# A change to a kernel

A Trainium2 kernel in raw Bass. Each change is traced through the code before it is run; then its result is given, and at the end why.

## The reference

~~~python
import numpy as np
import jax
import jax.numpy as jnp
def _softmax(x, axis=-1):
    return jax.nn.softmax(x, axis=axis)
def _gelu(x):
    return jax.nn.gelu(x, approximate=True)
def _silu(x):
    return jax.nn.silu(x)
def _sigmoid(x):
    return jax.nn.sigmoid(x)
def _layernorm(x, axis=-1, eps=1e-05):
    m = jnp.mean(x, axis=axis, keepdims=True)
    v = jnp.var(x, axis=axis, keepdims=True)
    return (x - m) / jnp.sqrt(v + eps)
def _scatter_add(tgt, idx, src, axis=0):
    return tgt.at[idx].add(src)
def _segment_sum(src, seg, n):
    return jax.ops.segment_sum(src, seg, n)
kernel_name = 'mk_vit_tower_cls_d1_tok_img768_r4_3d304e'
def setup_inputs(seed: int=0):
    np.random.seed(seed)
    _w = jnp.asarray
    def _rec_inputs():
        import jax
        import jax.numpy as jnp
        _rk = jax.random.key(seed)
        x = 7.57192e-06 + 1.00007 * jax.random.normal(jax.random.fold_in(_rk, 1), (128, 224, 224, 3), jnp.float32)
        cls_tok = 0.02 * jax.random.normal(jax.random.fold_in(_rk, 5), (1, 1, 192), jnp.float32)
        return (x, cls_tok)
    x, cls_tok = _rec_inputs()
    def _L0_tok_setup():
        import jax, jax.numpy as jnp
        import numpy as np
        IMG = 224
        P = 16
        HP = P // 2
        D = 192
        C_IN = 3
        B = 64
        def _crop_shift_pad(images, oh, ow):
            th = IMG - HP
            tw = IMG - HP
            out = jnp.zeros_like(images)
            return out.at[:, oh:oh + th, ow:ow + tw, :].set(images[:, oh:oh + th, ow:ow + tw, :])
        key = jax.random.key(seed)
        k1, k2 = jax.random.split(key, 2)
        images = jax.random.normal(k1, (B, IMG, IMG, C_IN), dtype=jnp.float32)
        pvs = P * P * C_IN * 5
        W = jax.random.normal(k2, (pvs, D), dtype=jnp.float32) * 0.02
        b = jnp.zeros((D,), dtype=jnp.float32)
        return {'images': images, 'W': W, 'b': b}
    _L0_tok_all = _L0_tok_setup()
    _L0_tok_in = {k: v for k, v in _L0_tok_all.items() if k in ('W', 'b')}
    del _L0_tok_all
    def _L0_attn_setup():
        import jax, jax.numpy as jnp
        import numpy as np
        B, T, D = (2, 1024, 192)
        H, HD = (6, D // 6)
        key = jax.random.key(seed)
        ks = jax.random.split(key, 8)
        s = 0.02
        return {'x': jax.random.normal(ks[0], (B, T, D), dtype=jnp.float32), 'Wq': jax.random.normal(ks[1], (D, D), dtype=jnp.float32) * s, 'Wk': jax.random.normal(ks[2], (D, D), dtype=jnp.float32) * s, 'Wv': jax.random.normal(ks[3], (D, D), dtype=jnp.float32) * s, 'Wo': jax.random.normal(ks[4], (D, D), dtype=jnp.float32) * s, 'anchor_w': jax.random.normal(ks[5], (H, HD, 6), dtype=jnp.float32) * s, 'anchors': jnp.sign(jax.random.normal(ks[6], (H, 6), dtype=jnp.float32)), 'lam': jnp.full((H,), 0.1, dtype=jnp.float32)}
    _L0_attn_all = _L0_attn_setup()
    _L0_attn_in = {k: v for k, v in _L0_attn_all.items() if k in ('Wq', 'Wk', 'Wv', 'Wo', 'anchor_w', 'anchors', 'lam')}
    del _L0_attn_all
    def _L0_ffn_setup():
        import jax, jax.numpy as jnp
        import numpy as np
        ACT_SCALE = 0.02
        W_SCALE = 0.01
        EFF_SCALE = ACT_SCALE * W_SCALE
        B, S, D, M = (8, 1024, 192, 192)
        key = jax.random.key(seed)
        kx, kw, kb = jax.random.split(key, 3)
        x = jax.random.normal(kx, (B, S, D), dtype=jnp.float32)
        weight_t = jax.random.randint(kw, (D, M), -128, 128, dtype=jnp.int32).astype(jnp.int8)
        bias = jax.random.normal(kb, (M,), dtype=jnp.float32)
        return {'x': x, 'weight_t': weight_t, 'bias': bias}
    _L0_ffn_all = _L0_ffn_setup()
    _L0_ffn_in = {k: v for k, v in _L0_ffn_all.items() if k in ('weight_t', 'bias')}
    del _L0_ffn_all
    return {'x': x, 'cls_tok': cls_tok, 'L0_tok_W': _L0_tok_in['W'], 'L0_tok_b': _L0_tok_in['b'], 'L0_attn_Wq': _L0_attn_in['Wq'], 'L0_attn_Wk': _L0_attn_in['Wk'], 'L0_attn_Wv': _L0_attn_in['Wv'], 'L0_attn_Wo': _L0_attn_in['Wo'], 'L0_attn_anchor_w': _L0_attn_in['anchor_w'], 'L0_attn_anchors': _L0_attn_in['anchors'], 'L0_attn_lam': _L0_attn_in['lam'], 'L0_ffn_weight_t': _L0_ffn_in['weight_t'], 'L0_ffn_bias': _L0_ffn_in['bias']}
def reference(x, cls_tok, L0_tok_W, L0_tok_b, L0_attn_Wq, L0_attn_Wk, L0_attn_Wv, L0_attn_Wo, L0_attn_anchor_w, L0_attn_anchors, L0_attn_lam, L0_ffn_weight_t, L0_ffn_bias):
    import jax
    import jax.numpy as jnp
    def _L0_tok_ref(images, W, b):
        import jax, jax.numpy as jnp
        import numpy as np
        IMG = 224
        P = 16
        HP = P // 2
        D = 192
        C_IN = 3
        B = 64
        def _crop_shift_pad(images, oh, ow):
            th = IMG - HP
            tw = IMG - HP
            out = jnp.zeros_like(images)
            return out.at[:, oh:oh + th, ow:ow + tw, :].set(images[:, oh:oh + th, ow:ow + tw, :])
        offsets = [(0, 0), (HP, 0), (0, HP), (HP, HP)]
        concat = jnp.concatenate([images] + [_crop_shift_pad(images, oh, ow) for oh, ow in offsets], axis=-1)
        Bn, _, _, C = concat.shape
        g = IMG // P
        x = concat.reshape(Bn, g, P, g, P, C)
        x = x.transpose(0, 1, 3, 2, 4, 5).reshape(Bn, g * g, P * P * C)
        return x @ W + b
    def _L0_attn_ref(x, Wq, Wk, Wv, Wo, anchor_w, anchors, lam):
        import jax, jax.numpy as jnp
        import numpy as np
        B, T, D = (2, 1024, 192)
        H, HD = (6, D // 6)
        b, t, d = x.shape
        scale = HD ** (-0.5)
        q = (x @ Wq.T).reshape(b, t, H, HD).transpose(0, 2, 1, 3)
        k = (x @ Wk.T).reshape(b, t, H, HD).transpose(0, 2, 1, 3)
        v = (x @ Wv.T).reshape(b, t, H, HD).transpose(0, 2, 1, 3)
        scores = jnp.einsum('bhqd,bhkd->bhqk', q, k) * scale
        anchor_h = jnp.einsum('hde,he->hd', anchor_w, anchors)
        anchor_sim = jnp.einsum('bhtd,hd->bht', q, anchor_h)
        scores = scores + (lam[None, :, None] * anchor_sim)[..., None]
        attn = jax.nn.softmax(scores, axis=-1)
        out = jnp.einsum('bhqk,bhkd->bhqd', attn, v)
        out = out.transpose(0, 2, 1, 3).reshape(b, t, d)
        return out @ Wo.T
    def _L0_ffn_ref(x, weight_t, bias):
        import jax, jax.numpy as jnp
        import numpy as np
        ACT_SCALE = 0.02
        W_SCALE = 0.01
        EFF_SCALE = ACT_SCALE * W_SCALE
        B, S, D, M = (8, 1024, 192, 192)
        orig_shape = x.shape
        x_flat = x.reshape(-1, orig_shape[-1])
        x_int8 = jnp.clip(jnp.round(x_flat / ACT_SCALE), -128, 127).astype(jnp.int8)
        acc_i32 = jnp.matmul(x_int8, weight_t, preferred_element_type=jnp.int32)
        out = acc_i32.astype(jnp.float32) * jnp.float32(EFF_SCALE) + bias
        return out.reshape(orig_shape[:-1] + (M,))
    h = _L0_tok_ref(x, L0_tok_W, L0_tok_b)
    h = jnp.concatenate([jnp.broadcast_to(cls_tok, (h.shape[0], 1, h.shape[2])), h], axis=1)
    h = h + _L0_attn_ref(_layernorm(h, axis=-1), L0_attn_Wq, L0_attn_Wk, L0_attn_Wv, L0_attn_Wo, L0_attn_anchor_w, L0_attn_anchors, L0_attn_lam)
    h = h + _L0_ffn_ref(_layernorm(h, axis=-1), L0_ffn_weight_t, L0_ffn_bias)
    return h
_drawn_inputs = setup_inputs
def setup_inputs(seed=0):
    import zlib
    import numpy as np
    out = dict(_drawn_inputs(seed))
    spreads = {'L0_tok_b': (0.0, 0.1), 'L0_attn_lam': (0.10000000149011612, 0.6)}
    factors = {'L0_attn_Wq': 8.0, 'L0_attn_Wk': 8.0, 'L0_attn_anchor_w': 8.0, 'L0_attn_anchors': 8.0}
    for name, (base, spread) in spreads.items():
        noise = np.random.default_rng([zlib.crc32(name.encode()), seed]).standard_normal(out[name].shape)
        drawn = base * np.exp(spread * noise) if base else spread * noise
        out[name] = jnp.asarray(drawn.astype(out[name].dtype))
    for name, factor in factors.items():
        out[name] = (out[name] * factor).astype(out[name].dtype)
    return out
~~~

## The kernel

This version passes the check below. Parts that the changes do not touch are left out, as marked.

~~~python
from contextlib import ExitStack
import concourse.bass as bass
from concourse import mybir
F32 = mybir.dt.float32
F32R = mybir.dt.float32r
BF16 = mybir.dt.bfloat16
I8 = mybir.dt.int8
ALU = mybir.AluOpType
ACT = mybir.ActivationFunctionType
AX_X = mybir.AxisListType.X
B, IMG, CH = 128, 224, 3
PT = 16
G = IMG // PT
HR = PT // 2
D = 192
H, HD = 6, 32
HG = H // 2
NTOK = G * G + 1
TP = NTOK + 1
TC = TP // 2
DC = D // 2
DA = 128
DB = D - DA
# ... lines 24 to 30 left out
LN_EPS = 1e-5
SCALE = HD ** -0.5
# ... lines 33 to 37 left out
Q, K, V, O = range(4)
RAW_ORDER = (1, 3, 0, 2, 4)
EARLY = 8
class At:
    def __init__(self, k, r, mod):
        self.k, self.r, self.mod = k, r, mod
    def plus(self, j):
        return At(self.k, self.r + j, self.mod)
# ... lines 46 to 52 left out
    def slot(self):
# ... lines 54 to 58 left out
    def pair(self):
# ... lines 60 to 62 left out
    def within(self, count):
        return not self.fixed or 0 <= self.n < count
    def reuses(self, slots):
        return not self.fixed or self.n >= slots
    def count(self, per, more):
        return self.k * (self.mod * per) + (self.r * per + more)
# ... lines 69 to 72 left out
def vit_block(nc, x, cls_tok, tok_w, tok_b, wq, wk, wv, wo, anchor_w, anchors, lam, ffn_w, ffn_b, out):
# ... lines 74 to 76 left out
    with ExitStack() as ctx:
        def sb(name, shape, dt=F32, where=ctx):
            return where.enter_context(nc.sbuf_tensor(name, shape, dt))
        def sem(name):
            return ctx.enter_context(nc.semaphore(name))
        banks = [ctx.enter_context(nc.psum_tensor(f"bank{i}", [128, 512], F32)) for i in range(4)]
        s_pair = ctx.enter_context(nc.psum_tensor("s_pair", [128, 2, 512], F32))
        o_bank = ctx.enter_context(nc.psum_tensor("o_bank", [128, 2, 512], F32))
# ... lines 85 to 93 left out
        minus_half = sb("minus_half", [128, 16])
# ... lines 95 to 102 left out
def norm_factors(nc, link, st, v, half):
    link(nc.gpsimd.tensor_tensor(v[0], st[:, :, 1], st[:, :, 4], ALU.add))
    link(nc.gpsimd.tensor_tensor(v[1], st[:, :, 1], st[:, :, 4], ALU.subtract))
    link(nc.gpsimd.tensor_tensor(v[2], st[:, :, 2], st[:, :, 5], ALU.add))
    link(nc.gpsimd.tensor_tensor(v[3], v[1], v[1], ALU.mult))
    link(nc.gpsimd.tensor_scalar(v[4], v[2], 1.0 / D, LN_EPS, ALU.mult, ALU.add))
    link(nc.gpsimd.tensor_scalar(v[5], v[3], 0.25, 0.0, ALU.mult, ALU.add))
# ... lines 110 to 125 stand in the diff
        s[n] for n in ("ctx", "tokens", "sb", "sem", "banks", "ident", "wa_hi", "wa_lo", "wb", "wb_rest", "wo_hi",
                       "wo_lo", "ffn_w_bf", "ffn_bias", "minus_half", "h_dram", "xn_dram", "x_rows"))
    h_t, xn_t, stats, ln = (s[n] for n in ("h_t", "xn_t", "stats", "ln"))
    e_t = sb("e_t", [128, 3, 3, 2, 3, D], F32, tokens)
# ... lines 130 to 146 left out
    bias = slice(DB, DB + 1)
# ... lines 148 to 171 left out
    passed = sem("passed")
# ... lines 173 to 192 left out
    def parts(i, src, dst):
        if i not in (Q, K):
            return ((src, dst[:, i, :]),)
        first, q_shared, k_shared, last = by_block(dst[:, Q:K + 1, :])
# ... lines 197 to 199 left out
    def k_bias_to(ap):
        first, q_shared, k_shared, last = by_block(ap[:, Q:K + 1, :])
# ... lines 202 to 216 left out
    def rows(eng, step):
        for t in range(2):
            step(At(0, t, 2))
        with eng.Fori(1, G // 2 - 1) as k:
            for r in range(2):
                step(At(k, r, 2))
        for t in range(G - 2, G):
            step(At(0, t, 2))
# ... lines 225 to 229 left out
    with nc.Block() as block:
# ... lines 231 to 328 left out
        def _(dve):
            def add(out, a, b):
# ... lines 331 to 334 left out
            def low(dst, src, hi, i):
                if i == K:
                    ins = nc.vector.scalar_tensor_tensor(out=dst, in0=src, scalar=SCALE, in1=hi.bitcast(F32),
                                                         op0=ALU.mult, op1=ALU.subtract)
                else:
                    ins = nc.vector.tensor_tensor(dst, src, hi.bitcast(F32), ALU.subtract)
# ... lines 341 to 417 left out
            def step(t):
                for j in range(G):
# ... lines 420 to 448 left out
                    if t.fixed and t.n == G - 2:
# ... lines 450 to 459 left out
                        if j == 12:
                            nc.vector.tensor_copy(wb_rest[0:DB, :, :], wb[0:DB, :, :].bitcast(F32)).then_inc(prep, 1)
# ... lines 462 to 466 left out
        def _(pool):
# ... lines 468 to 471 left out
            pool.memset(minus_half[:], -0.5).then_inc(ident_made, 1)
# ... lines 473 to 479 left out
            nc.gpsimd.tensor_tensor(left, w0, w2, ALU.add).then_inc(bottom_made, 1)
            nc.gpsimd.tensor_tensor(right[:, :, 1:3, :], w0[:, :, 1:3, :], w4[:, :, 1:3, :], ALU.add).then_inc(bottom_made, 1)
            for i, (pair, mask) in enumerate(((w4, m_left), (w2, m_right))):
                nc.gpsimd.tensor_scalar(pairs[lower, i, :, 1, :], pair[:, :, 1, :], mask[lower, 0:1], None,
                                        ALU.mult).then_inc(bottom_made, 1)
            pool.wait_ge(bottom_made, 4)
            nc.gpsimd.tensor_tensor(full, left, w4, ALU.add).then_inc(bottom_made, 1)
# ... lines 487 to 492 left out
            pool.dma_start(h_t[:, 0, G, :], s["cls_tok"][0, 0:1, :].broadcast_to([B, D])).then_inc(cls_landed, 16)
            pool.wait_ge(zeros_made, 1)
            pool.dma_start(h_dram[:, NTOK, :], h_t[:, 1, G, :]).then_inc(pads_stored, 16)
            pool.dma_start(xn_dram[:, NTOK, :], h_t[:, 1, G, :]).then_inc(pads_stored, 16)
            def step(t):
                first = t.fixed and t.n == 0
                last = t.fixed and t.n == G - 1
                T = G + 1 if first else EARLY if last else G
# ... lines 501 to 505 left out
                st = stats[:, p, 0:T, :]
                v = [ln[:, p, i, 0:T] for i in range(8)]
                at = [0]
                def link(ins):
                    at[0] += 1
                    ins.then_inc(ln_step, 1)
                    pool.wait_ge(ln_step, t.count(LN_PER, at[0]))
                    pool.sem_inc(passed, 1)
                norm_factors(nc, link, st, v, minus_half[:, 0:T])
                if not first:
                    pool.wait_ge(xn_stored, t.count(16, 16))
                    pool.sem_inc(passed, 1)
# ... lines 518 to 522 left out
                pool.sem_inc(passed, 1)
# ... lines 524 to 530 left out
def build_attention(nc, s):
    (ctx, attention, sb, sem, banks, ident, wa_hi, wa_lo, wb, wb_rest, wo_hi, wo_lo, ffn_w_bf, ffn_bias, minus_half,
     h_dram, xn_dram, out) = (
        s[n] for n in ("ctx", "attention", "sb", "sem", "banks", "ident", "wa_hi", "wa_lo", "wb", "wb_rest", "wo_hi",
                       "wo_lo", "ffn_w_bf", "ffn_bias", "minus_half", "h_dram", "xn_dram", "out"))
    h_t, xn_t, stats, ln, o_bank, s_pair = (s[n] for n in ("h_t", "xn_t", "stats", "ln", "o_bank", "s_pair"))
    pads_stored, cls_landed, h_stored, xn_stored, early_stored = s["tokens_stored"]
    NS, NP, NX = 2, 3, 3
# ... lines 539 to 545 stand in the diff
        return sb(name, shape, dt, attention)
    xn_in = tile("xn_in", [TC, NX, 2, DA + 2 * DB])
    x_hi = tile("x_hi", [DA, NP, 2, 2, TP], F32R)
    x_lo = tile("x_lo", [DA, NP, 2, 2, TP], F32R)
    qk_hi = tile("qk_hi", [BLOCK, 3, 2 * TP], F32R)
    qk_lo = tile("qk_lo", [BLOCK, 3, 2 * TP], F32R)
    st = tile("st", [DA, NP, 2 * H, 2, TP], F32R)
    q_st, k_st = st[:, :, 0:H, :, :], st[:, :, H:2 * H, :, :]
    vals = tile("vals", [TC, NS, 2, H, HD])
    ones = tile("ones", [TC, HD])
    neg_max = tile("neg_max", [TC, NS, 2, H])
    max_parts = tile("max_parts", [TC, NS, 2, 2 * H], F32R)
    max_rows = tile("max_rows", [2 * H, NS, TP], F32R)
# ... lines 559 to 566 stand in the diff
    rough = tile("rough", [DA, 2, TP])
    att_t = tile("att_t", [DA, 2, TP])
    a_mix = tile("a_mix", [DA, NS, 2, TP], F32R)
    a_lo = tile("a_lo", [DA, NS, TP], F32R)
# ... lines 571 to 578 stand in the diff
    T_BANK, MISC = banks[0], banks[1:4]
    O_ROWS, SUM_ROWS = o_bank[:, 0, :], o_bank[:, 1, :]
    FIRST, REST = slice(0, TP), slice(TP, 2 * TP)
    def wide(bank, parts):
        return bank[0:parts, 0:2 * TP].rearrange("p (a n) -> p a n", a=2)
    def rows(bank):
        return bank[0:TC, 0:2 * D].rearrange("p (a n) -> p a n", a=2)
    xn_landed = [sem(f"xn_landed{i}") for i in range(MOD)]
    h_landed = [sem(f"h_landed{i}") for i in range(MOD)]
    stacked = [sem(f"stacked{i}") for i in range(NP)]
    first_stacked = sem("first_stacked")
    max_landed = [sem(f"max_landed{i}") for i in range(MOD)]
    y_stored = [sem(f"y_stored{i}") for i in range(MOD)]
    consts = sem("consts")
    ones_made = sem("ones_made")
    rows_made = sem("rows_made")
# ... lines 595 to 598 left out
    xt_done, qk_done, vp_done, scored, mt_done = map(sem, ("xt_done", "qk_done", "vp_done", "scored", "mt_done"))
    st_done, av_done, sums_done, op_done, qt_done, ff_done = map(sem, (
        "st_done", "av_done", "sums_done", "op_done", "qt_done", "ff_done"))
    xhi_done, qkhi_done, v_done, exp_done, mrow_done, log_done, near_done, ahi_done, qxt_done = map(sem, (
# ... lines 603 to 614 stand in the diff
        assert first % MOD == last % MOD == 0
        for i in range(-5, first):
            step(At(0, i, MOD))
        with eng.Fori(first // MOD, last // MOD) as k:
            for r in range(MOD):
# ... lines 620 to 628 left out
    def stack_one(eng, image, block, copy, src):
        eng.dma_start(st[stack_rows(copy), 0, 4 * block:4 * block + 4, image, :].bitcast(F32),
                      src[:, block, image * TP:(image + 1) * TP].bitcast(F32))\
            .then_inc(stacked[0] if image else first_stacked, 16)
    def store_max_rows(eng, a):
        eng.wait_ge(mrow_done, a.count(1, 1))
        eng.dma_start(q_st[MAX_HI:MAX_LO + 1:4, a.pair, :, a.two, :].bitcast(F32), max_rows[:, a.two, :].bitcast(F32))\
            .then_inc(max_landed[a.slot], 16)
    def turned_into(f):
        return MISC[0] if f.fixed and f.n == 1 else MISC[2]
    with nc.Block() as block:
        @block.sync
        def _(sp):
# ... lines 642 to 647 stand in the diff
                by_chunk = xn_dram[n.n].rearrange("(c p) d -> p c d", p=TC)
                sp.dma_start(xn_in[:, n.slot % NX, :, 0:D], by_chunk).then_inc(xn_landed[n.slot], 16)
                sp.dma_start(xn_in[:, n.slot % NX, :, D:DA + 2 * DB], by_chunk[:, :, DA:D]).then_inc(xn_landed[n.slot], 16)
            def step(i):
                f, p, a, c, k, ahead = i.plus(5), pair_of(i), i.plus(1), i.plus(-1), i.plus(-5), i.plus(7)
# ... lines 653 to 665 left out
                if c.within(B):
                    if c.reuses(NS):
                        sp.wait_ge(h1_done, c.count(1, 1 - NS))
                    sp.dma_start(h_in[:, c.two, :, :], h_dram[c.n].rearrange("(c p) d -> p c d", p=TC))\
                        .then_inc(h_landed[c.slot], 16)
                if ahead.within(B):
                    load_xn(ahead)
                if leads(p) and odd:
                    sp.wait_ge(queries_made, NP)
                    sp.wait_ge(ones_made, NP)
                    sp.wait_ge(qkhi_done, p.pair_count(3, 1))
                    stack_one(sp, 0, 0, 0, qk_hi)
                    stack_one(sp, 0, 0, 1, qk_hi)
# ... lines 679 to 684 stand in the diff
                    stack_one(sp, 0, 2, 0, qk_lo)
                    stack_one(sp, 1, 0, 0, qk_hi)
                    stack_one(sp, 1, 0, 1, qk_hi)
# ... lines 688 to 692 left out
                if k.within(B):
                    sp.wait_ge(y_done, k.count(1, 1))
                    sp.dma_start(out[k.n, 0:TC, :], y[:, k.two, 0, :]).then_inc(y_stored[k.slot], 16)
                    sp.dma_start(out[k.n, TC:NTOK, :], y[0:NTOK - TC, k.two, 1, :]).then_inc(y_stored[k.slot], 16)
                if usual and odd:
                    sp.wait_ge(qkhi_done, p.pair_count(3, 2))
                    stack(p, 1, 0, qk_hi)
                    stack(p, 1, 2, qk_hi)
                    sp.wait_ge(qklo_done, p.pair_count(3, 1))
# ... lines 702 to 707 stand in the diff
            sp.wait_ge(last_row_xn, G - EARLY)
            sp.dma_start(xn_dram[:, (G - 1) * G + 1 + EARLY:NTOK, :], xn_t[:, EARLY:G, :]).then_inc(last_row_stored, 16)
            sp.wait_ge(last_row_stored, 32)
# ... lines 711 to 717 left out
            for n in range(B - MOD, B):
                sp.wait_ge(y_stored[n % MOD], 32 * (n // MOD + 1))
        @block.tensor
        def _(pe):
# ... lines 722 to 748 left out
            def project_output(bank, n):
# ... lines 750 to 754 left out
                    for i, (weights, inputs) in enumerate(pairs):
                        last = pe.matmul(bank[0:TC, c * D:(c + 1) * D], inputs, weights, start=i == 0,
                                         stop=i == len(pairs) - 1)
# ... lines 758 to 764 stand in the diff
                    pe.wait_ge(max_done, n.count(HG, h // 2))
                for c in range(2):
                    last = pe.matmul(s_pair[0:TC, h % 2, c * TP:(c + 1) * TP],
                                     q_st[:, n.pair, h, n.two, c * TC:(c + 1) * TC], k_st[:, n.pair, h, n.two, :],
                                     start=True, stop=True)
                last.then_inc(scored, 1)
            def score_t(n, h):
                if h == 0:
                    pe.wait_ge(max_landed[n.slot], n.landed(16))
                if n.reuses(1) or h >= 1:
                    pe.wait_ge(exp_done, n.count(H, h))
# ... lines 776 to 779 left out
                last.then_inc(st_done, 1)
            def add_values(n, h, kc):
                kk = TC if kc == 0 else NTOK - TC
                at, cols = (h, FIRST) if h < SIDE else (h - SIDE, REST)
                pe.matmul(O_ROWS[at * HD:(at + 1) * HD, cols], vals[0:kk, n.two, kc, h, :],
                          probs[0:kk, n.two, h, kc, :], start=kc == 0, stop=kc == 1)
            def attend_first(n):
                pe.wait_ge(exp_done, n.count(H, SIDE))
                pe.wait_ge(v_done, n.count(1, 1))
                if n.reuses(1):
                    pe.wait_ge(rough_done, n.count(1, 0))
# ... lines 791 to 793 left out
            def attend_rest(n):
                pe.wait_ge(exp_done, n.count(H, H))
                for kc in range(2):
                    kk = TC if kc == 0 else NTOK - TC
                    for h in range(SIDE, H):
                        add_values(n, h, kc)
                    for h in range(SIDE, H):
                        to = (h - SIDE + 2) * HD
# ... lines 802 to 813 stand in the diff
                has_f, has_a, has_b, has_c, has_e, has_g = (n.within(B) for n in (f, a, b, c, e, g))
                p, odd = pair_of(i), i.r % 2 == 1
                has_p = p.within(B)
# ... lines 817 to 833 left out
                if has_g:
                    pe.wait_ge(quant_done, g.count(2, 2))
                    if g.plus(1).within(B):
                        pe.wait_ge(h1_done, g.count(1, 2))
                    else:
                        pe.wait_ge(qxt_done, g.count(1, 0))
                    turn(MISC[0], qx, g.two, (DC, DC)).then_inc(qt_done, 1)
                if has_b:
                    pe.wait_ge(mrow_done, b.count(1, 1))
                    project_values(MISC[1], b).then_inc(vp_done, 1)
# ... lines 844 to 848 left out
                if has_p and odd:
                    if has_g:
                        pe.wait_ge(qxt_done, g.count(1, 1))
                    elif g.plus(1).within(B):
                        pe.wait_ge(h1_done, g.count(1, 2))
# ... lines 854 to 861 left out
                if has_g:
# ... lines 863 to 865 left out
                    else:
                        pe.wait_ge(y_done, g.count(1, 0))
# ... lines 868 to 876 left out
                if has_f:
                    pe.wait_ge(xn_landed[f.slot], f.landed(32))
# ... lines 879 to 881 left out
                    turn(turned_into(f), xn_in, f.slot % NX, (DA, 2 * DB)).then_inc(xt_done, 1)
# ... lines 883 to 888 left out
                if has_e:
                    pe.wait_ge(ahi_done, e.count(1, 1))
                    pe.wait_ge(alo_done, e.count(1, 1))
                    pe.wait_ge(pool_lo, e.count(1, 1))
# ... lines 893 to 897 left out
                    project_output(MISC[0], e).then_inc(op_done, 1)
                if has_b:
                    score_t(b, 3)
                if has_a:
                    pe.wait_ge(mpart_done, a.count(2, 2))
                    if has_g:
                        pe.wait_ge(y_done, g.count(1, 1))
# ... lines 905 to 913 left out
        def _(act):
            def copy(dst, src, done, **affine):
                nc.scalar.activation(dst, src, ACT.Copy, **affine).then_inc(done, 1)
# ... lines 917 to 923 stand in the diff
                if block == 0 and p.reuses(2):
# ... lines 925 to 941 stand in the diff
                    act.wait_ge(qt_done, g.count(1, 1))
                    if g.reuses(NS):
                        act.wait_ge(ff_done, g.count(1, 1 - NS))
                    copy(qx_t[:, g.two, :, :], wide(MISC[0], DC), qxt_done, bias=-MAGIC)
                if has_c:
                    exps(c, 5)
                if has_b:
                    act.wait_ge(vp_done, b.count(1, 1))
                    if b.reuses(NS):
                        act.wait_ge(av_done, b.count(1, 1 - NS))
# ... lines 952 to 973 left out
                if has_e:
                    act.wait_ge(att_done, e.count(1, 1))
# ... lines 976 to 978 left out
                if has_f:
                    act.wait_ge(xt_done, f.count(1, 1))
                    if f.reuses(MOD):
                        act.wait_ge(vp_done, f.count(1, 1 - MOD))
# ... lines 983 to 985 left out
                if has_c:
                    act.wait_ge(av_done, c.count(1, 1))
                    nc.scalar.activation(log_sum[0:DB, 1, :], O_ROWS[DB:DA, REST], ACT.Ln).then_inc(log_done, 1)
                    act.wait_ge(sums_done, c.count(1, 1))
                    nc.scalar.activation(log_sum[:, 0, :], SUM_ROWS[:, FIRST], ACT.Ln).then_inc(log_done, 1)
# ... lines 991 to 995 left out
                if has_a:
                    act.wait_ge(mt_done, a.count(1, 1))
                    if a.reuses(NS):
                        before = a.plus(-NS)
                        act.wait_ge(max_landed[before.slot], before.landed(16))
# ... lines 1001 to 1007 left out
            act.wait_ge(rows_made, 7)
            for pair in range(NP):
                copy(k_st[:, pair, :, :, :].rearrange("p h s n -> p (h s) n"),
                     key_rows[:].unsqueeze(1).broadcast_to([DA, 2 * H, TP]), ones_made)
            images(act, step)
        @block.vector
        def _(dve):
# ... lines 1015 to 1021 stand in the diff
            def low(p, block, bank):
                dve.wait_ge(qkhi_done, p.pair_count(3, block + 1))
                if block == 0 and p.reuses(2):
# ... lines 1025 to 1031 stand in the diff
                f, a, c, e, q, g = (i.plus(j) for j in (5, 1, -1, -2, -3, -4))
                has_f, has_a, has_c, has_e, has_q, has_g = (n.within(B) for n in (f, a, c, e, q, g))
                p, odd = pair_of(i), i.r % 2 == 1
                has_p = p.within(B)
                if has_a:
# ... lines 1037 to 1041 left out
                if has_e:
                    nc.vector.tensor_tensor(unity[:, 0, :], SUM_ROWS[:, FIRST], near[:, 0, :],
                                            ALU.mult).then_inc(unity_done, 1)
                if has_a:
                    maxima(a, 1)
                if has_e:
                    dve.wait_ge(unity_done, e.count(1, 1))
                    dve.wait_ge(rough_done, e.count(1, 1))
                    if e.reuses(1):
                        dve.wait_ge(pool_lo, e.count(1, 0))
                        dve.wait_ge(alo_done, e.count(1, 0))
                    nc.vector.scalar_tensor_tensor(out=att_t[:], in0=unity[:], scalar=2.0, in1=rough[:],
                                                   op0=ALU.subtract, op1=ALU.mult).then_inc(att_done, 1)
                if has_p and odd:
                    low(p, 1, MISC[0])
                if has_g:
                    dve.wait_ge(ff_done, g.count(1, 1))
                    dve.wait_ge(hb_done, g.count(1, 1))
                    if g.reuses(NS):
                        before = g.plus(-NS)
                        dve.wait_ge(y_stored[before.slot], before.landed(32))
                    nc.vector.scalar_tensor_tensor(out=y[:, g.two, :, :], in0=rows(MISC[1]), scalar=EFF,
                                                   in1=hb[:, g.two, :, :], op0=ALU.mult, op1=ALU.add)\
# ... lines 1065 to 1082 stand in the diff
                        dve.wait_ge(vp_done, f.count(1, 1 - MOD))
                    for ic, rows_in in enumerate((DA, DB)):
                        last = nc.vector.tensor_tensor(x_lo[0:rows_in, f.pair, f.two, ic, :],
                                                       wide(turned_into(f), rows_in)[:, ic, :],
                                                       x_hi[0:rows_in, f.pair, f.two, ic, :].bitcast(F32), ALU.subtract)
                    last.then_inc(xlo_done, 1)
                if has_q:
                    dve.wait_ge(ln2_step, q.count(LN2_PER, LN2_PER))
                    nc.vector.tensor_scalar(qx[:, q.two, :, :], qx[:, q.two, :, :], 2.0 * ACT_INV, MAGIC, ALU.mult,
# ... lines 1092 to 1098 stand in the diff
                    dve.wait_ge(quant_done, q.count(2, 1))
                    nc.vector.tensor_scalar(qx[:, q.two, :, :], qx[:, q.two, :, :], MAGIC + 127.0, MAGIC - 128.0,
                                            ALU.min, ALU.max).then_inc(quant_done, 1)
                if has_e:
                    dve.wait_ge(op_done, e.count(1, 1))
# ... lines 1104 to 1119 stand in the diff
            nc.vector.memset(log_sum[DB:DA, 1, :], 0.0).then_inc(consts, 1)
            nc.vector.memset(unity[DB:DA, 1, :], 0.0).then_inc(consts, 1)
            dve.wait_ge(last_row_ln, 9)
            for j in range(EARLY, G):
                nc.vector.tensor_scalar(xn_t[:, j, :], h_t[:, LAST, j, :], ln[:, LAST, 7, j:j + 1],
                                        ln[:, LAST, 6, j:j + 1], ALU.add, ALU.mult).then_inc(last_row_xn, 1)
            for im in range(2):
                nc.vector.memset(x_lo[DB:BIAS_LO + 1, :, im, 1, :].bitcast(F32), 1.0).then_inc(consts, 1)
            dve.wait_ge(rows_made, 7)
            for pair in range(NP):
                nc.vector.tensor_copy(q_st[:, pair, :, :, :].rearrange("p h s n -> p (h s n)"),
                                      query_row[:].broadcast_to([DA, 2 * H * TP])).then_inc(queries_made, 1)
            images(dve, step)
# ... lines 1133 to 1177 stand in the diff
                                            ffn_bias[:].unsqueeze(1).broadcast_to([TC, 2, D]), ALU.add).then_inc(hb_done, 1)
            made = [0]
            def link_last(ins):
                made[0] += 1
                ins.then_inc(last_row_ln, 1)
# ... lines 1183 to 1185 left out
            def put(ap, row, value):
                pool.affine_select(out=ap, in_=ap, compare_op=ALU.not_equal, fill=value, base=-row,
                                   pattern=[[0, ap.shape[1]]], channel_multiplier=1).then_inc(rows_made, 1)
            pool.memset(query_row[:], 0.0).then_inc(rows_made, 1)
            pool.memset(key_rows[:], 0.0).then_inc(rows_made, 1)
            pool.wait_ge(rows_made, 2)
            put(query_row[:], PAD, NO_SCORE)
            put(key_rows[:], MAX_HI, 1.0)
            pool.wait_ge(rows_made, 4)
# ... lines 1195 to 1201 stand in the diff
        "L0_attn_anchor_w", "L0_attn_anchors", "L0_attn_lam", "L0_ffn_weight_t", "L0_ffn_bias"]
_OUTS = [((B, NTOK, D), "float32")]
def kernel(**inputs):
# ... lines 1205 to 1210 left out
    for name in _INS:
# ... lines 1212 to 1215 left out
        if name in ("L0_attn_Wq", "L0_attn_Wk", "L0_attn_Wv"):
            a = a.T
            if name != "L0_attn_Wv":
                at = 4 if name == "L0_attn_Wq" else 2
                heads = a.reshape(D, H, HD).transpose(0, 2, 1)
# ... lines 1221 to 1235 left out
~~~

## The check

Each version is built for the chip and then run in the instruction-level simulator with its race detector on. The run must end, and the outputs must be finite and agree with the reference within bounds. A version can fail by a data race, a semaphore race, a deadlock, NaN or inf, wrong values, a read of memory that it has not written, or a refusal by the build. The simulator fills memory that was never written with NaN and refuses most reads of bytes that still belong to an earlier tile. The race detector takes semaphore waits and drains, with what follows from them, as order. Queue order serves between TensorE's matmuls and transposes, except in the row-tile case below; on another engine it does not order a compute instruction's write after an earlier compute instruction's read, whatever the distance. It also counts as data races, when nothing orders them, two engines on one PSUM bank and 32-partition quadrant, reads included; two matmuls from different row tiles of one tiling mode into one bank and quadrant; and two Pool instructions in which different Q7 cores both read or both write the same 16 partitions, the cores being counted from each operand's start partition. A wait on an engine's compute instruction covers its earlier compute instructions. Most reads of SBUF or PSUM bytes last written under another tensor's name are refused, padding included.

## Change 1, to the kernel above

~~~diff
--- before.py
+++ after.py
@@ -110,16 +110,6 @@
     link(nc.gpsimd.tensor_tensor(v[4], v[4], v[5], ALU.add))
     link(nc.gpsimd.tensor_tensor(v[6], v[4], half, ALU.pow))
     link(nc.gpsimd.tensor_scalar(v[7], v[0], -0.5, 0.0, ALU.mult, ALU.add))
-def pair_factors(nc, link, st, v, by_tile, half):
-    def issue(ins):
-        link(ins, False)
-    issue(nc.gpsimd.tensor_tensor(by_tile[:, :, 0:2], st[:, :, 1:3], st[:, :, 4:6], ALU.add))
-    link(nc.gpsimd.tensor_tensor(v[2], st[:, :, 1], st[:, :, 4], ALU.subtract))
-    issue(nc.gpsimd.tensor_tensor(v[3], v[2], v[2], ALU.mult))
-    issue(nc.gpsimd.tensor_scalar(v[4], v[1], 4.0 / D, 4.0 * LN_EPS, ALU.mult, ALU.add))
-    link(nc.gpsimd.tensor_scalar(v[7], v[0], -0.5, 0.0, ALU.mult, ALU.add))
-    link(nc.gpsimd.tensor_tensor(v[5], v[4], v[3], ALU.add))
-    link(nc.gpsimd.tensor_tensor(v[6], v[5], half, ALU.pow))
 def build_tokens(nc, s):
     (ctx, tokens, sb, sem, banks, ident, wa_hi, wa_lo, wb, wb_rest, wo_hi, wo_lo, ffn_w_bf, ffn_bias, minus_half,
      h_dram, xn_dram, x_rows) = (
@@ -539,7 +529,7 @@
     MOD = 2 * NP
     BLOCK = 4 * HD
     MAX_HI, MAX_LO, PAD = 3, 7, 11
-    STACKS = 9 * 16
+    STACKS, FIRST_STACKS = 10 * 16, 9 * 16
     SIDE = 4
     NO_SCORE = -1e30
     def tile(name, shape, dt=F32):
@@ -559,8 +549,7 @@
     probs = tile("probs", [TC, NS, H, 2, TP])
     key_rows = tile("key_rows", [DA, TP])
     query_row = tile("query_row", [DA, 1])
-    shift = tile("shift", [TC, MOD, 2, H])
-    key_sum = tile("key_sum", [TC, NS, SIDE, TP])
+    zero_rows = tile("zero_rows", [2, 2 * TP])
     log_sum = tile("log_sum", [DA, 2, TP])
     near = tile("near", [DA, 2, TP])
     unity = tile("unity", [DA, 2, TP])
@@ -571,8 +560,10 @@
     h_in = tile("h_in", [TC, NS, 2, D])
     h1 = tile("h1", [TC, NS, 2, D])
     hb = tile("hb", [TC, NS, 2, D])
-    st2 = tile("st2", [TC, NS, 2, 6])
-    ln2 = tile("ln2", [TC, NS, 9, 2])
+    h_sum = tile("h_sum", [TC, NS, 2])
+    h_var = tile("h_var", [TC, NS, 2])
+    square = tile("square", [TC, 2, D])
+    ln2 = tile("ln2", [TC, NS, 3, 2])
     qx = tile("qx", [TC, NS, 2, D])
     qx_t = tile("qx_t", [DC, NS, 2, TP], BF16)
     y = tile("y", [TC, NS, 2, D])
@@ -603,12 +594,12 @@
         "xhi_done", "qkhi_done", "v_done", "exp_done", "mrow_done", "log_done", "near_done", "ahi_done", "qxt_done"))
     xlo_done, qklo_done, max_done, mpart_done, alo_done = map(sem, (
         "xlo_done", "qklo_done", "max_done", "mpart_done", "alo_done"))
-    shift_done = sem("shift_done")
-    unity_done, rough_done, att_done, h1_done, st2_done, quant_done, y_done = map(sem, (
-        "unity_done", "rough_done", "att_done", "h1_done", "st2_done", "quant_done", "y_done"))
+    unity_done, rough_done, att_done, h1_done, quant_done, y_done = map(sem, (
+        "unity_done", "rough_done", "att_done", "h1_done", "quant_done", "y_done"))
+    mean_done, var_done = sem("mean_done"), sem("var_done")
     ln2_step, hb_done, passed = sem("ln2_step"), sem("hb_done"), sem("passed2")
-    pool_sums, pool_lo = sem("pool_sums"), sem("pool_lo")
-    LN2_PER = 9
+    pool_lo = sem("pool_lo")
+    LN2_PER = 4
     LAST = (G - 1) % 2
     def images(eng, step):
         first, last = 2 * MOD, B - 8
@@ -642,6 +633,11 @@
             def stack(p, block, copy, src):
                 sp.dma_start(st[stack_rows(copy), p.pair, 4 * block:4 * block + 4, :, :].bitcast(F32),
                              src[:, block, :].bitcast(F32)).then_inc(stacked[p.pair], 16)
+            def clear_maxima(p):
+                if p.reuses(MOD):
+                    sp.wait_ge(st_done, p.count(H, (2 - MOD) * H))
+                sp.dma_start(q_st[MAX_HI:MAX_LO + 1:4, p.pair, :, :, :].rearrange("p h s n -> p h (s n)").bitcast(F32),
+                             zero_rows[:].unsqueeze(1).broadcast_to([2, H, 2 * TP])).then_inc(stacked[p.pair], 16)
             def load_xn(n):
                 if n.reuses(NX):
                     sp.wait_ge(xt_done, n.count(1, 1 - NX))
@@ -679,6 +675,7 @@
                     sp.wait_ge(qklo_done, p.pair_count(3, 1))
                     stack_one(sp, 0, 0, 2, qk_lo)
                     sp.wait_ge(qklo_done, p.pair_count(3, 2))
+                    clear_maxima(p)
                     stack_one(sp, 0, 1, 1, qk_lo)
                 elif leads(p):
                     sp.wait_ge(qklo_done, p.pair_count(3, 3))
@@ -702,6 +699,7 @@
                     stack(p, 0, 2, qk_lo)
                     sp.wait_ge(qklo_done, p.pair_count(3, 2))
                     stack(p, 1, 1, qk_lo)
+                    clear_maxima(p)
                 if a.within(B) and not leads(a):
                     store_max_rows(sp, a)
             sp.dma_start(h_dram[:, (G - 1) * G + 1:NTOK, :], h_t[:, LAST, 0:G, :]).then_inc(last_row_stored, 16)
@@ -758,7 +756,7 @@
                 return last
             def score(n, h):
                 if h == 0 and n.fixed and n.n == 0:
-                    pe.wait_ge(first_stacked, STACKS)
+                    pe.wait_ge(first_stacked, FIRST_STACKS)
                 elif h == 0:
                     pe.wait_ge(stacked[n.pair], n.landed(STACKS))
                 if h % 2 == 0 and (n.reuses(1) or h >= 2):
@@ -802,12 +800,13 @@
                         last = pe.matmul(O_ROWS[to:to + HD, REST], ones[0:kk, :], probs[0:kk, n.two, h, kc, :],
                                          start=kc == 0, stop=kc == 1)
                 last.then_inc(av_done, 1)
-                pe.wait_ge(pool_sums, n.count(2, 2))
                 if n.reuses(1):
                     pe.wait_ge(unity_done, n.count(1, 0))
-                for h in range(SIDE):
-                    last = pe.matmul(SUM_ROWS[h * HD:(h + 1) * HD, FIRST], ones[:], key_sum[:, n.two, h, :],
-                                     start=True, stop=True)
+                for kc in range(2):
+                    kk = TC if kc == 0 else NTOK - TC
+                    for h in range(SIDE):
+                        last = pe.matmul(SUM_ROWS[h * HD:(h + 1) * HD, FIRST], ones[0:kk, :], probs[0:kk, n.two, h, kc, :],
+                                         start=kc == 0, stop=kc == 1)
                 last.then_inc(sums_done, 1)
             def step(i):
                 f, a, b, c, e, g = (i.plus(j) for j in (5, 1, 0, -1, -2, -4))
@@ -917,7 +916,7 @@
             def exps(n, h):
                 act.wait_ge(st_done, n.count(H, h + 1))
                 if h == 0 and n.reuses(NS):
-                    act.wait_ge(av_done, n.count(1, 1 - NS))
+                    act.wait_ge(sums_done, n.count(1, 1 - NS))
                 nc.scalar.activation(probs[:, n.two, h, :, :], wide(T_BANK, TC), ACT.Exp).then_inc(exp_done, 1)
             def high(p, block, bank):
                 act.wait_ge(qk_done, p.pair_count(3, block + 1))
@@ -925,17 +924,23 @@
                     before = p.plus(-2)
                     act.wait_ge(stacked[before.pair], before.landed(STACKS))
                     if leads(before):
-                        act.wait_ge(first_stacked, STACKS)
+                        act.wait_ge(first_stacked, FIRST_STACKS)
                 nc.scalar.activation(qk_hi[:, block, :], bank[:, 0:2 * TP], ACT.Copy).then_inc(qkhi_done, 1)
             def step(i):
-                f, a, b, c, e, g = (i.plus(j) for j in (5, 1, 0, -1, -2, -4))
-                has_f, has_a, has_b, has_c, has_e, has_g = (n.within(B) for n in (f, a, b, c, e, g))
+                f, a, b, c, e, q, g = (i.plus(j) for j in (5, 1, 0, -1, -2, -3, -4))
+                has_f, has_a, has_b, has_c, has_e, has_q, has_g = (n.within(B) for n in (f, a, b, c, e, q, g))
                 p, odd = pair_of(i), i.r % 2 == 1
                 has_p = p.within(B)
                 if has_p and odd:
                     high(p, 0, MISC[2])
                 elif has_p:
                     high(p, 2, MISC[2])
+                if has_q:
+                    act.wait_ge(mean_done, q.count(1, 1))
+                    for cc in range(2):
+                        nc.scalar.activation(square[:, cc, :], h1[:, q.two, cc, :], ACT.Square,
+                                             bias=ln2[:, q.two, 0, cc:cc + 1],
+                                             accum_out=h_var[:, q.two, cc:cc + 1]).then_inc(var_done, 1)
                 if has_c:
                     exps(c, 4)
                 if has_g:
@@ -1015,7 +1020,7 @@
             def maxima(n, j):
                 dve.wait_ge(scored, n.count(H, 2 * j + 2))
                 if j == 0 and n.reuses(NS):
-                    dve.wait_ge(shift_done, n.count(1, 1 - NS))
+                    dve.wait_ge(mpart_done, n.count(2, 2 - 2 * NS))
                 both = s_pair[0:TC, :, 0:2 * TP].rearrange("p h (c n) -> p h c n", c=2)[:, :, :, 0:NTOK]
                 nc.vector.tensor_reduce(out=neg_max[:, n.two, :, 2 * j:2 * j + 2].rearrange("p c h -> p h c"), in_=both,
                                         axis=AX_X, op=ALU.max, negate=True).then_inc(max_done, 1)
@@ -1025,7 +1030,7 @@
                     before = p.plus(-2)
                     dve.wait_ge(stacked[before.pair], before.landed(STACKS))
                     if leads(before):
-                        dve.wait_ge(first_stacked, STACKS)
+                        dve.wait_ge(first_stacked, FIRST_STACKS)
                 nc.vector.tensor_tensor(qk_lo[:, block, :], bank[:, 0:2 * TP], qk_hi[:, block, :].bitcast(F32),
                                         ALU.subtract).then_inc(qklo_done, 1)
             def step(i):
@@ -1065,18 +1070,11 @@
                         .then_inc(y_done, 1)
                 if has_a:
                     maxima(a, 2)
-                if has_e:
-                    dve.wait_ge(ahi_done, e.count(1, 1))
-                    nc.vector.tensor_tensor(a_mix[DB:DA, e.two, 1, :], att_t[0:DB, 1, :],
-                                            a_mix[0:DB, e.two, 1, :].bitcast(F32), ALU.subtract).then_inc(alo_done, 1)
                 if has_a:
                     dve.wait_ge(max_done, a.count(HG, HG))
-                    nc.vector.tensor_tensor(shift[:, a.slot, :, :], shift[:, a.slot, :, :], neg_max[:, a.two, :, :],
-                                            ALU.add).then_inc(shift_done, 1)
-                    dve.wait_ge(shift_done, a.count(1, 1))
                     if a.reuses(NS):
                         dve.wait_ge(mt_done, a.count(1, 1 - NS))
-                    nc.vector.tensor_copy(max_parts[:, a.two, :, 0:H], shift[:, a.slot, :, :]).then_inc(mpart_done, 1)
+                    nc.vector.tensor_copy(max_parts[:, a.two, :, 0:H], neg_max[:, a.two, :, :]).then_inc(mpart_done, 1)
                 if has_f:
                     dve.wait_ge(xhi_done, f.count(1, 1))
                     if f.reuses(MOD):
@@ -1092,7 +1090,7 @@
                                             ALU.add).then_inc(quant_done, 1)
                 if has_a:
                     dve.wait_ge(mpart_done, a.count(2, 1))
-                    nc.vector.tensor_tensor(max_parts[:, a.two, :, H:2 * H], shift[:, a.slot, :, :],
+                    nc.vector.tensor_tensor(max_parts[:, a.two, :, H:2 * H], neg_max[:, a.two, :, :],
                                             max_parts[:, a.two, :, 0:H].bitcast(F32),
                                             ALU.subtract).then_inc(mpart_done, 1)
                 if has_q:
@@ -1104,16 +1102,14 @@
                     dve.wait_ge(h_landed[e.slot], e.landed(16))
                     if e.reuses(NS):
                         dve.wait_ge(hb_done, e.count(1, 1 - NS))
-                    nc.vector.tensor_tensor(h1[:, e.two, :, :], h_in[:, e.two, :, :], rows(MISC[0]),
-                                            ALU.subtract).then_inc(h1_done, 1)
+                    for cc in range(2):
+                        last = nc.vector.scalar_tensor_tensor(out=h1[:, e.two, cc, :], in0=h_in[:, e.two, cc, :], scalar=1.0,
+                                                              in1=rows(MISC[0])[:, cc, :], op0=ALU.mult,
+                                                              op1=ALU.subtract, accum_out=h_sum[:, e.two, cc:cc + 1])
+                    last.then_inc(h1_done, 1)
                 if has_c:
                     dve.wait_ge(near_done, c.count(1, 1))
                     nc.vector.tensor_tensor(unity[0:DB, 1, :], O_ROWS[DB:DA, REST], near[0:DB, 1, :], ALU.mult)
-                if has_e:
-                    dve.wait_ge(h1_done, e.count(1, 1))
-                    for cc in range(2):
-                        last = nc.vector.bn_stats(st2[:, e.two, cc, :], h1[:, e.two, cc, :])
-                    last.then_inc(st2_done, 1)
                 if has_c:
                     nc.vector.tensor_tensor(rough[:], wide(O_ROWS, DA), near[:], ALU.mult).then_inc(rough_done, 1)
             nc.vector.memset(ones[:], 1.0).then_inc(consts, 1)
@@ -1133,45 +1129,44 @@
         @block.gpsimd
         def _(pool):
             def step(i):
-                b, c, e, q = i, i.plus(-1), i.plus(-2), i.plus(-3)
-                def add_keys(n, first):
-                    heads = slice(first, first + 2)
-                    pool.wait_ge(exp_done, n.count(H, first + 2))
-                    if first == 0 and n.reuses(NS):
-                        pool.wait_ge(sums_done, n.count(1, 1 - NS))
-                    nc.gpsimd.tensor_tensor(key_sum[:, n.two, heads, :], probs[:, n.two, heads, 0, :],
-                                            probs[:, n.two, heads, 1, :], ALU.add).then_inc(pool_sums, 1)
-                v = [ln2[:, q.two, j, :] for j in range(9)]
+                e, q = i.plus(-2), i.plus(-3)
+                mean, var, factor = (ln2[:, q.two, j, :] for j in range(3))
                 at = [0]
-                def link(ins, needed=True):
+                def link(ins):
                     at[0] += 1
                     ins.then_inc(ln2_step, 1)
-                    if needed:
-                        pool.wait_ge(ln2_step, q.count(LN2_PER, at[0]))
-                        pool.sem_inc(passed, 1)
+                    pool.wait_ge(ln2_step, q.count(LN2_PER, at[0]))
+                    pool.sem_inc(passed, 1)
                 if q.within(B):
-                    pool.wait_ge(st2_done, q.count(1, 1))
-                    pair_factors(nc, link, st2[:, q.two, :, :], v, ln2[:, q.two, :, :].rearrange("p j c -> p c j"),
-                                 minus_half[0:TC, 0:2])
-                if c.within(B):
-                    add_keys(c, 2)
+                    pool.wait_ge(var_done, q.count(2, 2))
+                    pool.sem_inc(passed, 1)
+                    link(nc.gpsimd.tensor_scalar(var, h_var[:, q.two, :], 4.0 / D, 4.0 * LN_EPS, ALU.mult, ALU.add))
+                    link(nc.gpsimd.tensor_tensor(factor, var, minus_half[0:TC, 0:2], ALU.pow))
                 if q.within(B):
                     if q.reuses(NS):
                         pool.wait_ge(qt_done, q.count(1, 1 - NS))
                         pool.sem_inc(passed, 1)
+                    pool.wait_ge(mean_done, q.count(1, 1))
+                    pool.sem_inc(passed, 1)
                     for cc in range(2):
-                        nc.gpsimd.tensor_scalar(qx[:, q.two, cc, :], h1[:, q.two, cc, :], v[7][:, cc:cc + 1],
-                                                v[6][:, cc:cc + 1], ALU.add, ALU.mult).then_inc(ln2_step, 1)
+                        nc.gpsimd.tensor_scalar(qx[:, q.two, cc, :], h1[:, q.two, cc, :], mean[:, cc:cc + 1],
+                                                factor[:, cc:cc + 1], ALU.add, ALU.mult).then_inc(ln2_step, 1)
                 if e.within(B):
                     pool.wait_ge(ahi_done, e.count(1, 1))
                     if e.reuses(NS):
                         pool.wait_ge(op_done, e.count(1, 1 - NS))
                     nc.gpsimd.tensor_tensor(a_lo[:, e.two, :], att_t[:, 0, :], a_mix[:, e.two, 0, :].bitcast(F32),
                                             ALU.subtract).then_inc(pool_lo, 1)
-                if b.within(B):
-                    add_keys(b, 0)
+                    pool.wait_ge(pool_lo, e.count(1, 1))
+                    nc.gpsimd.tensor_tensor(a_mix[DB:DA, e.two, 1, :], att_t[0:DB, 1, :],
+                                            a_mix[0:DB, e.two, 1, :].bitcast(F32), ALU.subtract).then_inc(alo_done, 1)
+                    pool.wait_ge(alo_done, e.count(1, 1))
+                    pool.sem_inc(passed, 1)
                 if e.within(B):
                     pool.wait_ge(h1_done, e.count(1, 1))
+                    pool.sem_inc(passed, 1)
+                    nc.gpsimd.tensor_scalar(ln2[:, e.two, 0, :], h_sum[:, e.two, :], -1.0 / D, 0.0, ALU.mult,
+                                            ALU.add).then_inc(mean_done, 1)
                     if e.reuses(NS):
                         pool.wait_ge(y_done, e.count(1, 1 - NS))
                     nc.gpsimd.tensor_tensor(hb[:, e.two, :, :], h1[:, e.two, :, :],
@@ -1195,7 +1190,7 @@
             put(key_rows[:], MAX_LO, 1.0)
             pool.wait_ge(rows_made, 5)
             put(key_rows[:, NTOK:TP], PAD, 1.0)
-            pool.memset(shift[:], 0.0).then_inc(rows_made, 1)
+            pool.memset(zero_rows[:], 0.0).then_inc(rows_made, 1)
             pool.wait_ge(last_row_xn, G - EARLY)
             images(pool, step)
 _INS = ["x", "cls_tok", "L0_tok_W", "L0_tok_b", "L0_attn_Wq", "L0_attn_Wk", "L0_attn_Wv", "L0_attn_Wo",
~~~

### Trace

1. The diff in order.
- `pair_factors` removed.
- Constants: `STACKS` becomes 160, `FIRST_STACKS` is 144.
- Tiles: `shift`, `key_sum`, `st2` go; `zero_rows`, `h_sum`, `h_var`, `square`, smaller `ln2` arrive.
- Semaphores: `shift_done`, `st2_done`, `pool_sums` go; `mean_done`, `var_done` arrive; `LN2_PER` is 4.
- SP: `clear_maxima`, called in the lead branch and the usual odd branch.
- PE: `score` waits 144 for image 0; row sums come from `probs` in two passes.
- ACT: `exps` waits `sums_done`; `high` uses the new constants; a Square pass is added.
- DVE: `maxima` waits `mpart_done`; `alo` and `shift` are removed; `h1` is split with `accum_out`; `bn_stats` is gone.
- Pool: mean, var and factor rewritten, `alo` added, `add_keys` removed, `zero_rows` memset.

2. `rows_made`. Two memsets, four `put` calls and the final memset make 7, as before, so both `wait_ge(rows_made, 7)` are met. SP reads `zero_rows` after `queries_made` reaches `NP`, which DVE raises only after that 7. The source is written, under its own name, before its first read.

3. Do the row sums still agree? TC = 99, so kc=0 uses 99 key rows and kc=1 uses 98, leaving out the pad key. Each `h` owns quadrant `h*32` of `SUM_ROWS`, and `start=kc == 0` clears that quadrant alone, so the interleaved groups do not clear each other (the Trainium skill's PSUM page confines the clear to bank and written quadrants). `probs` is now read until `sums_done`, and `exps` waits `sums_done` for n-2. Overwriting of the previous sums is held by `unity_done`. Closed.

4. Second layer norm. `mean = -h_sum/D`; ACT sums (h1+mean)²; `var = 4*(that/D + eps)`; the power -0.5 gives half the inverse deviation, and DVE's `2.0 * ACT_INV` restores it. The `ln2_step` count is var, factor and two `qx`: 4, equal to `LN2_PER`. Values agree, taking `accum_out` as a sum; the Trainium skill does not say which reduction DVE's `scalar_tensor_tensor` uses.

5. Are the reused buffers of step 4 held? For image m, Pool writes `mean` in step m+2 after `h1_done(m)`. DVE raised that after waiting `ln2_step` for m-1 in full, so Pool's earlier `qx` reads of m-2 are done. Earlier in that step Pool waited `var_done` for m-1, so ACT's bias reads of m-2 are done too. ACT waits `mean_done(m)` before rewriting `square` and `h_var`, which therefore follows the Square of m-1 and Pool's `h_var` reads of m-2. `h1` is rewritten by DVE one step after its full `ln2_step` wait, and Pool reaches that count only after `var_done`. `h_sum` is held by `hb_done`. All closed by those waits.

6. Could ACT's early `mean_done` wait hang? In step i it needs image i-3, which Pool produces in its step i-1 from DVE's and PE's step i-1. Those use ACT work of step i-1 or earlier, so no printed wait closes a cycle.

7. Moved `alo`. The output starts at partition 64 and the inputs at 0, so Pool cores 0 to 3 write partitions that other instructions give to cores 4 to 7. `wait_ge(pool_lo, ...)` stands before it and `wait_ge(alo_done, ...)` after. `op_done` for e-2 guards the old `a_mix`, and PE still waits `alo_done`. DVE lost its `ahi_done` wait, which also ordered the `att_t` read of `unity` before its rewriting. DVE's `op_done(e)` wait now supplies this, since PE waited `ahi_done(e)`, which ACT raised after `att_done(e)`.

8. `maxima`. `count(2, 2 - 2*NS)` is 2n-2, that is both `mpart_done` increments of n-2. These are the last readers of `neg_max`, so that closes.

9. Usual `clear_maxima`. For p=6 it waits `st_done` at 6·6 + (2-6)·6 = 12, images 0 and 1 finished; a middle pair p=60 waits 336, images through 55; the last pair p=126 waits 732, images through 121. The old maxima stores landed before those `st_done` values, because `score_t` waits `max_landed`. The clear adds 16 to `stacked[p.pair]`, making ten transfers, and `score` waits 160 per use. Ordered both ways.

10. Lead pair. Can image 0 be scored while its rows are being cleared? The destination is `q_st[MAX_HI:MAX_LO + 1:4, p.pair, :, :, :]`: partitions 3 and 7, pair 0, all heads, both images. `p.reuses(MOD)` is false, so nothing is waited for. The increment goes to `stacked[0]`, where nine image-1 stacks plus the clear give 160; image 1 waits for that.

11. Image 0 does not. `score` for n=0 runs `pe.wait_ge(first_stacked, FIRST_STACKS)`, and 144 is nine image-0 stacks, which `stack_one` credits separately. Its matmul then reads `q_st[:, n.pair, h, n.two, ...]`, every partition of pair 0, image 0, rows 3 and 7 included. No printed wait leads from `stacked[0]` to that read for heads 0 to 3.

12. Is SP's issue order enough? `stack_one(sp, 0, 1, 1, qk_lo)` is issued after the clear and raises `first_stacked`. The Trainium skill's DMA page says completion is not FIFO per issuing engine: each transfer uses its own set of SDMA engines, and a later one's full count says nothing of an earlier one's remaining engines. The clear has two outer partitions; the stack covers others. By that warning alone the read of rows 3 and 7 looks unordered with the clear.

13. The same clear also meets image 0's maxima. The store of `max_rows` into those rows follows `mrow_done`, which follows the scores. The engine issuing image 0's store is left out. The zeros match the initial zeros, so an early read gives right values, but a late clear would erase a stored maximum.

14. Forecast: the counts, the layer norm and the moved Pool work should hold. The fault met first should be the lead pair's clear against image 0's score reads, a data race present on every schedule unless the detector credits DMA queue order, which the stated rules do not grant.

Verdict before the run: it fails with a data race (chance of passing: 35 in 100).

### Result

The version passed the check. It also gave the right result on a Trainium2 chip.

## Why change 1 passed

A near version gave wrong values:

~~~text
output 0 (128, 197, 192): relative error 7.114e-01 (under 2e-2 is asked for); farthest at (28, 27, 173): -87.21146392822266 for -46.85066604614258
~~~

From that version to this one (the hunks that bear on the fault; 6 others are left out):

~~~diff
--- before.py
+++ after.py
@@ -1148,8 +1141,6 @@
                     pool.wait_ge(var_done, q.count(2, 2))
                     pool.sem_inc(passed, 1)
-                    link(nc.gpsimd.tensor_scalar(var, h_var[:, q.two, :], 1.0 / D, LN_EPS, ALU.mult, ALU.add))
+                    link(nc.gpsimd.tensor_scalar(var, h_var[:, q.two, :], 4.0 / D, 4.0 * LN_EPS, ALU.mult, ALU.add))
                     link(nc.gpsimd.tensor_tensor(factor, var, minus_half[0:TC, 0:2], ALU.pow))
-                if c.within(B):
-                    add_keys(c, 2)
                 if q.within(B):
                     if q.reuses(NS):
~~~

The near version broke at the scale of the second layer norm. DVE multiplies `qx` by `2.0 * ACT_INV`, so Pool must supply half the inverse deviation. `4.0 / D, 4.0 * LN_EPS` makes four times (variance + eps), and `pow` -0.5 gives that half. The removed `pair_factors` carried the same 4.0 factors.

The near version has `1.0 / D, LN_EPS`. Its `factor` is twice as large, so the quantised input doubles and clips at half the deviation it should. The message fits: -87.21 for -46.85, about 1.86 times, finite. The direct row sums also differ between the two versions, but add the same probabilities, and the first kernel passed with `key_sum`. The deciding rule comes from the code.

The lead pair's clear was reported by no detector. Image 0's 144 includes `stack_one(sp, 0, 1, 1, qk_lo)`, issued after the clear on SP. With the wait for 144, that issue order puts the clear's write before image 0's read, since the stack uses all 16 SDMA engines, the clear's two among them, and by the DMA page each engine's increment lands only after its earlier writes. `query_row` already put zeros in rows 3 and 7, so an early read sees the same value. The chip result was right.

The trace in hindsight. Step 14 went wrong. Step 12 called the clear unordered with image 0's score by the DMA page alone; step 14 took that lack of completion order as the detector's rule and made it a race on every schedule, saying that the stated rules grant no queue order. The check's text says a wait on an engine's compute instruction covers its earlier compute instructions. `first_stacked` cannot reach `FIRST_STACKS` without `stack_one(sp, 0, 1, 1, qk_lo)`, which stands right after `clear_maxima(p)`. That rule does not extend to the clear's write, since the clear is a DMA and not a compute instruction. Step 12's use of the page does not stand either: the page's warning is of engines that the later DMA does not use, and here the later stack uses all 16, the clear's two among them. Step 13 had rightly seen that the zeros match, so an early read gives right values.

Step 4 is right and covers the line where the near version failed: it derived the half factor from `2.0 * ACT_INV`. Its recount of `ln2_step` holds, as do step 9's 12, 336 and 732.

To carry over. When a normalisation is rewritten for another engine, carry its scale through to the consumer, here the 4.0 against `2.0 * ACT_INV`. For a clear ahead of stacked DMAs, judge the checker's stated order and the DMA page's order separately, and compare the cleared value with what is already there.
